# A change to a kernel

A Trainium2 kernel in raw Bass. Each change is traced through the code before it is run; then its result is given, and at the end why.

## The inputs

From the reference program:

~~~python
kernel_name = 'mk_xattn_ffn_d2_seqx_r4_552c55'
~~~

The reference program's inputs, by name, type and shape:

~~~text
x: float32 [4, 512, 256]
ctx_1024: float32 [4, 1601, 256]
mask_BxSxS2_bk1: bool [4, 512, 1601]
L0_xattn_W_kv: float32 [256, 512]
L0_xattn_b_kv: float32 [512]
L0_xattn_W_q: float32 [256, 256]
L0_xattn_b_q: float32 [256]
L0_xattn_W1: float32 [256, 1024]
L0_xattn_b1: float32 [1024]
L0_xattn_W2: float32 [1024, 256]
L0_xattn_b2: float32 [256]
L0_ffn_norm_w: float32 [256]
L0_ffn_gate_w: float32 [8, 256]
L0_ffn_gate_b: float32 [8]
L0_ffn_mlp1_w: float32 [8, 512, 256]
L0_ffn_mlp1_b: float32 [8, 512]
L0_ffn_mlp2_w: float32 [8, 256, 256]
L0_ffn_mlp2_b: float32 [8, 256]
L1_xattn_Wq: float32 [256, 1024]
L1_xattn_Wk: float32 [256, 1024]
L1_xattn_Wv: float32 [256, 1024]
L1_xattn_Wo: float32 [1024, 256]
L1_xattn_bo: float32 [256]
L1_ffn_router_w: float32 [256, 64]
L1_ffn_router_b: float32 [64]
L1_ffn_w1: float32 [64, 256, 64]
L1_ffn_b1: float32 [64, 64]
L1_ffn_w2: float32 [64, 64, 256]
L1_ffn_b2: float32 [64, 256]
L1_ffn_sw1: float32 [2, 256, 512]
L1_ffn_sb1: float32 [2, 512]
L1_ffn_sw2: float32 [2, 512, 256]
L1_ffn_sb2: float32 [2, 256]
~~~

## The kernel

This version passes the check below. Parts that the changes do not touch are left out, as marked.

~~~python
from contextlib import ExitStack
import concourse.bass as bass
from concourse import mybir
F32 = mybir.dt.float32
BF16 = mybir.dt.bfloat16
F32R = mybir.dt.float32r
U8 = mybir.dt.uint8
I32 = mybir.dt.int32
U32 = mybir.dt.uint32
ACT = mybir.ActivationFunctionType
ALU = mybir.AluOpType
AX = mybir.AxisListType
P = 128
B, S, D = 4, 512, 256
S2 = 1601
KD = D // P
QT = S // P
NT = B * QT
S2P = S2 + 1
KT = -(-S2 // P)
KLAST = S2 - (KT - 1) * P
E0, I0 = 8, 256
GR = 2
GT = NT // GR
NB = (GT * P * 2 + E0 * (P - 1)) // P
NCH = -(-NB // 4)
OWN = 14
TABLES = 3 + 8
E1, H1 = 64, 64
ES, HS = 2, 512
TOP1 = 8
NP = E1 // 2
XT_N = NT // 2
# ... lines 34 to 40 stand in the diff
W0 = S2 - WIN
LN_EPS = 1e-5
RMS_EPS = 1.1920928955078125e-07
BIG = 3.4028234663852886e38
LIMIT, ALPHA = 7.0, 1.702
MASKED = 3.0e38
SKEW = 80
COLS = {}
ROWS = {}
def _place(table, parts):
    at = 0
    for name, n in parts:
        table[name] = (at, n)
        at += n
    return at
NCOLS = _place(COLS, [("bq", KD), ("bk", KD), ("bv", KD), ("b1", 8), ("mlp1_b", 4 * E0), ("l1_b1", 4 * ES),
# ... lines 57 to 62 left out
def build_program(nc, x, ctxT, ctx, mask, cols, rows, l0_wqT, l0_wkT, l0_wv, l0_w1, l0_w2, gate_wT,
                  mlp1, mlp2, mlp1_bT, mlp2_b, l1_wp, router_w, l1_w1, l1_w2, l1_b2,
                  x1_w1, x1_w2, x1_b1, out):
    with ExitStack() as ctx_all:
        def sem(name):
            return ctx_all.enter_context(nc.semaphore(name))
        def keep(name, shape, dt=F32):
# ... lines 70 to 72 left out
            def sb(name, shape, dt=F32):
                return stack.enter_context(nc.sbuf_tensor(name, shape, dt))
# ... lines 75 to 79 left out
        R = keep("R", [P, NROWS])
        stT, sb = arena()
        ZT = sb("ZT", [P, B, 2, KD, S], F32R)
        stT.close()
        stY, sb = arena()
# ... lines 85 to 87 left out
        stU, sb = arena()
# ... lines 89 to 92 left out
        stZ, sb = arena()
        x_m = sb("x_m", [P, XT_N, E1], F32R)
        x_rk = sb("x_rk", [P, XT_N, E1])
        stZ.close()
        stZ, sb = arena()
        x_key = sb("x_key", [P, XT_N, E1])
        stZ.close()
        Z = keep("Z", [P, QT, D])
        st = keep("st", [P, NT, 6])
        mv = keep("mv", [P, NT, 2])
        ve = keep("ve", [P, NT])
        rs = keep("rs", [P, NT])
        ve2 = keep("ve2", [P, 2, QT])
        rs2 = keep("rs2", [P, 2, QT])
        flag = keep("flag", [P, 1], I32)
        e_at = keep("e_at", [P, GR, 2, GT], I32)
        e_wk = keep("e_wk", [P, NT, 2])
        fl_a = keep("fl_a", [P, NT])
        fl_b = keep("fl_b", [P, NT])
        fl_s = keep("fl_s", [P, 2])
# ... lines 113 to 120 stand in the diff
            return R[:, ROWS[name][0]:ROWS[name][0] + ROWS[name][1]]
        stR, sb = arena()
        e_tri = sb("e_tri", [P, P])
        e_ones = sb("e_ones", [P, P])
        b_lg = sb("b_lg", [P, QT, E0])
        b_top = sb("b_top", [P, QT, 8])
        b_ix = sb("b_ix", [P, QT, 8], U32)
        b_if = sb("b_if", [P, QT, 2])
        b_d = sb("b_d", [P, NT])
        e_own = [sb(f"e_own{k}", [P, NT, E0]) for k in range(2)]
        e_c = sb("e_c", [P, 4, 4 + GT, E0])
        e_ac = sb("e_ac", [P, B, 2, QT])
        e_sel = sb("e_sel", [P, 2, GT, E0])
        e_pf = sb("e_pf", [P, 2, GT])
        e_iota = sb("e_iota", [P, 24], I32)
# ... lines 136 to 147 left out
        stW, sb = arena()
# ... lines 149 to 151 left out
        stA, sb = arena()
# ... lines 153 to 177 left out
        stB, sb = arena()
        memM["w1"].append([sb(f"m_w1{h}1", [P, KD, 512], F32R) for h in range(2)])
        memM["w2"].append([sb(f"m_w2{h}1", [P, 4, D], F32R) for h in range(2)])
# ... lines 181 to 200 left out
        stD, sb = arena()
        d_w1r, d_w2r = sb("d_w1r", [P, KD, 512]), sb("d_w2r", [P, 4, D])
        stD.close()
        stD, sb = region("x_gap_below", AT_GAP)
        x_zero = sb("x_zero", [P, D])
        stD.close()
        stD, sb = region("x_k_below", AT_GAP)
        x_k = [[sb(f"x_k{j}0", [P, XT_N, TOP1])[:, :, :] for j in range(3)]]
        stD.close()
        stD, sb = region("x_c_below", AT_C)
# ... lines 211 to 213 left out
        stD, sb = region("x_stage_below", AT_C)
# ... lines 215 to 218 left out
        stD, sb = region("x_b_below", AT_B)
# ... lines 220 to 228 left out
        x_top8 = sb("x_top8", [P, QT, TOP1])
# ... lines 230 to 233 left out
        stD, sb = region("x_a_below", AT_A)
        x_tri = sb("x_tri", [P, P], F32R)
        x_ones = sb("x_ones", [P, P], F32R)
        x_sign = sb("x_sign", [P, P])
        x_siota = sb("x_siota", [P, P])
        x_ctab = sb("x_ctab", [P, E1])
        x_n = sb("x_n", [P, NP])
        x_col = sb("x_col", [P, 8])
        x_c = sb("x_c", [P, 6, 48])
        x_w = [sb("x_w0", [P, XT_N, E1])]
        x_b1 = sb("x_b1", [NP, P])
        stD.close()
        x_iw = x_w[0][:, 0:2, :].rearrange("p t e -> p (t e)").bitcast(I32)
        x_ic = x_w[0][:, 2, 0:1].bitcast(I32)
        x_one, x_upper = (x_w[0][:, i:i + 2, :].rearrange("p t e -> p (t e)") for i in (4, 6))
        stD, sb = region("d_s1_below", AT_S1)
        d_w1 = [[sb(f"d_w1{h}0", [P, KD, 512], F32R) for h in range(2)]]
# ... lines 251 to 266 stand in the diff
        xt_w1 = sb("xt_w1", [P, NP, KD, P])
        d_h.append([sb(f"d_h{h}1", [P, 4, 512], F32R) for h in range(2)])
        stD.close()
        stD, sb = region("xt_rows_below", AT_S2)
        xt_rows = [sb(f"xt_rows1{i}", [P, TOP1, D]) for i in range(4)]
        xt_rows = [[sb(f"xt_rows0{i}", [P, TOP1, D]) for i in range(2)], xt_rows]
        stD.close()
        stD, sb = region("d_s3_below", AT_S3)
        xt_w2 = sb("xt_w2", [P, NP, D])
        x_w.append(sb("x_w1", [P, XT_N, E1]))
        x_keep1 = sb("x_keep1", [P, 480])
        stD.close()
        stD, sb = region("d_w1_below", AT_S3)
        d_w1.append([sb(f"d_w1{h}1", [P, KD, 512], F32R) for h in range(2)])
        d_w2.append([sb(f"d_w2{h}1", [P, 4, D], F32R) for h in range(2)])
        d_wT = [sb(f"d_wT{b}", [E1 + ES, 512]) for b in range(B)]
# ... lines 283 to 287 left out
        def eights(v):
            return v.rearrange("p (i k) -> p i k", k=TOP1)
        x_at = x_kept(0, 64, lambda v: eights(v.bitcast(I32)))
        x_wk = x_kept(64, 64, eights)
        x_thr = x_kept(128, NX, lambda v: v)
        x_xb = x_kept(224, NX, lambda v: v)
        x_of = x_kept(320, NXC, lambda v: v[0:1, :].bitcast(I32))
        x_top = x_kept(416, 64, eights)
# ... lines 296 to 309 left out
        stC, sb = arena()
# ... lines 311 to 323 left out
        c_qk.append([sb(f"c_qk{h}{PG - 1}", [P, 2 * KD, P], F32R) for h in range(2)])
# ... lines 325 to 339 left out
        c_v.append(sb("c_v1", [P, 4, PG * P]))
# ... lines 341 to 349 left out
        stG, sb = arena()
# ... lines 351 to 368 left out
        def each(eng, n, steps, peel=True):
# ... lines 370 to 429 left out
        def ln_high(act, s, b, j, bank):
            parts, ps = ln_places(s, b, j, bank)
            act.wait_ge(LN["turned"], (s * B + b) * 2 + j + 1)
            act.activation(parts[0], ps, ACT.Copy).then_inc(LN["hi"], 1)
# ... lines 434 to 437 left out
        def ln_dve(dve, s, after=None, batches=range(B)):
# ... lines 439 to 445 left out
        def ln_pe(pe, s, after=None, batches=range(B)):
# ... lines 447 to 451 left out
        def ln_act(act, s, after=None, batches=range(B)):
# ... lines 453 to 473 left out
        def a_sync(sp):
# ... lines 475 to 494 left out
            sp.dma_start(R[:, :], rows.partition_broadcast(P)).then_inc(A["wv_in"], 16)
# ... lines 496 to 647 left out
        def a_act(act):
            def product():
                act.wait_ge(A["wp"], 1)
                act.activation(a_w[0][:, 0, :, :], PS[:, 4, :].rearrange("p (k d) -> p k d", k=KD), ACT.Copy
# ... lines 652 to 660 left out
            def context(b, k):
                act.wait_ge(A["ctxT_in"], b * 16 + 16)
                act.activation(a_c[0][:, k, 0:S2], a_cT[:, k, :], ACT.Copy).then_inc(A["ctx_hi"], 1)
            def attended(n):
                act.wait_ge(A["ut"], n + 1)
                act.wait_ge(A["t_out_dve"], min(n + 2, NT) * len(TG))
                act.activation(a_u[0][:, :, n % QT * P:(n % QT + 1) * P],
                               PS[:, 7, 0:KD * P].rearrange("p (k t) -> p k t", k=KD), ACT.Copy).then_inc(A["u_hi"], 1)
# ... lines 669 to 673 left out
            def plain_high(b):
                act.wait_ge(A["nat_in"], b * 32 + 32)
                wait_past(act, A["u"], b * QT)
                for t0, nt in TG:
                    w = P if t0 + nt < KT else KLAST
                    act.activation(a_nat[0][0:w, t0:t0 + nt, :], a_raw_nat[0:w, t0:t0 + nt, :], ACT.Copy
                                   ).then_inc(A["nat_hi"], 1)
            def flags(n):
                b, i = n // QT, n % QT
                act.wait_ge(flag_in, b * 16 + 16)
                for at, into in ((slice(0, W0), fl_a), (slice(W0, S2), fl_b)):
                    act.activation(fl_m[:, i, at], fl_m[:, i, at], ACT.Copy, accum_out=into[:, n:n + 1]
# ... lines 686 to 694 left out
            act.activation(a_w[0][:, 1, :, :], a_raw[:, 2, :, :], ACT.Copy).then_inc(A["w_hi"], 1)
            for n in range(NT):
# ... lines 697 to 711 left out
                for g, (t0, nt) in enumerate(TG):
# ... lines 713 to 716 left out
                    act.activation(a_pt[0][0:w, t0:t0 + nt, :], turned_probabilities(n, g, w), ACT.Copy).then_inc(A["t_out_act"], 1)
# ... lines 718 to 904 left out
        def split_act(act, F, mem):
            def split(g, wpar):
                act.wait_ge(F["w_in"], g * 32 + 32)
                wait_past(act, F["y"], (g - 1) * B)
                act.activation(mem["w1"][wpar][0][:, :, :], mem["w1r"][:, :, :], ACT.Copy).then_inc(F["w1_hi"], 1)
# ... lines 910 to 925 left out
        def dense_high(act, g):
# ... lines 927 to 932 left out
            act.activation(memM["w1"][g][0][:, :, :], memM["w1r"][:, :, :], ACT.Copy).then_inc(M["w1_hi"], 1)
            act.activation(memM["w2"][g][0][:, :, :], memM["w2r"][:, :, :], ACT.Copy).then_inc(M["w2_hi"], 1)
# ... lines 935 to 944 left out
        def high_hidden(eng, F, mem, u, b, m, KTH, ready, source_unit=None):
            eng.wait_ge(ready, (u if source_unit is None else source_unit) * KTH + m + 1)
            wait_past(eng, F["y"], u - 1)
            if eng is nc.scalar:
                i = eng.activation(mem["h"][b % 2][0][:, m, :], mem["hf"][:, m, :], ACT.Copy)
# ... lines 950 to 960 left out
        SP_ = {k: sem("e_" + k) for k in ("w_in", "counted", "planned", "moved0", "moved1", "z_in0", "z_in1",
                                          "b_in", "pre", "t", "zt", "h", "swiglu", "sig", "ht", "ht_out", "y", "y_out",
                                          "stored0", "stored1", "stored2", "stored3")}
        NY = 4
        PL = 16
# ... lines 966 to 972 left out
        def stored_until(eng, q):
            for i in range(NY):
                eng.wait_ge(SP_[f"stored{i}"], 16 * len(range(i, q, NY)))
# ... lines 976 to 1012 left out
        def early_high(act, k, which, i):
# ... lines 1014 to 1019 left out
            act.activation(into[0], raw, ACT.Copy).then_inc(PF["hi"], 1)
# ... lines 1021 to 1030 left out
        def b_sync(sp):
# ... lines 1032 to 1047 left out
            def load_chunk(c):
# ... lines 1049 to 1054 left out
                qs = chunk_blocks(c)
                n0 = qs[0] % NB
                sp.dma_start(e_z[c % 2][:, 0:len(qs), :],
                             zs[c // NCH][n0 * P:(n0 + len(qs)) * P].rearrange("(n p) d -> p n d", p=P)
# ... lines 1059 to 1063 left out
            for q in range(GR * NB):
# ... lines 1065 to 1080 left out
                sp.wait_ge(SP_["y_out"], q + 1)
                sp.dma_start(ys[q // NB][q % NB * P:(q % NB + 1) * P], e_y[q % NY][:, :]).then_inc(SP_[f"stored{q % NY}"], 16)
# ... lines 1083 to 1105 left out
        def combine(dve, b, of=range(2 * QT)):
# ... lines 1107 to 1295 left out
        def mb_act(act):
# ... lines 1297 to 1315 left out
            def turned(q):
# ... lines 1317 to 1319 left out
                act.activation(e_zt[q % 3][:, :, :], PS[:, 0, 0:D].rearrange("p (k t) -> p k t", k=KD), ACT.Copy
                               ).then_inc(SP_["zt"], 1)
            expert = {}
            def prefill(q):
# ... lines 1324 to 1332 left out
                act.activation(PS[:, 2 + q % 2, :], expert_biases(g)[:, bass.ds(expert[q], 1), :].squeeze(1), ACT.Copy
# ... lines 1334 to 1337 left out
            def out_of(q):
                act.wait_ge(SP_["y"], q + 1)
                wait_past(act, SP_[f"stored{q % NY}"], 16 * (q // NY))
                act.activation(e_y[q % NY][:, :], PS[:, 4 + q % 2, 0:D], ACT.Copy).then_inc(SP_["y_out"], 1)
            def prefill_output(q):
# ... lines 1343 to 1349 left out
                else:
                    act.wait_ge(SP_["y_out"], q - 1)
                act.activation(PS[:, 4 + q % 2, 0:D], e_b2[late][:, bass.ds(expert[q], 1), :].squeeze(1), ACT.Copy, scale=ALPHA
# ... lines 1353 to 1370 left out
            act.activation(b_gate[0][:, :, :], b_gate_raw[:, :, :], ACT.Copy).then_inc(BR["w_hi"], 1)
# ... lines 1372 to 1464 left out
        def mb_dve(dve):
# ... lines 1466 to 1593 left out
            def tick(q):
# ... lines 1595 to 1618 left out
                for k, part in enumerate([(0, 0, 2), (0, 2, 4), (0, 4, 6), (0, 6, 8)]):
                    if q == 28 + k:
                        combine(dve, 0, range(*part[1:]))
# ... lines 1622 to 1702 left out
        XR = {k: from_zero("x_" + k) for k in (
            "piece", "out", "top", "at", "keys", "wk", "staged", "fill0", "fill1", "scat00", "scat01", "scat10", "scat11")}
        XR |= {"const": (A["qp"], 8), "zero": (A["nb"], 16), "rw_in": (M["w_in"], 64), "rw_hi": (M["w1_hi"], 2),
               "rw_lo": (M["w_lo"], 4), "nm": (A["qp_lo"], 8), "exp": (A["u_hi"], 16), "w": (A["u_lo"], 16),
               "m": (A["o_lo"], 8), "own": (A["csum"], 20), "plan": (A["ctx_lo"], 8), "own_of": (A["nat_lo"], 16),
               "rank": (A["w_lo"], 4), "pos": (A["w_hi"], 2)}
        XT = {"tab": (A["w_in"], 32), "zin0": (A["wv_in"], 32), "zin1": (A["ctxT_in"], 64), "zin2": (A["nat_in"], 128),
              "t": (A["s"], 16), "zt": (A["t_out_act"], 64), "w1c": (A["qp_hi"], 8), "z": (A["u"], 16), "silu": (A["exp"], 32),
              "h": (A["t_out_dve"], 64), "y": (A["ut"], 16), "y_out": (A["norm"], 16), "sum": (A["own"], 64),
              "stored0": (SP_["stored0"], 192), "stored1": (SP_["stored1"], 192), "stored2": (SP_["stored2"], 176),
              "stored3": (SP_["stored3"], 176), "rows0": (SP_["moved0"], 768), "rows1": (SP_["moved1"], 256),
              "rows2": (XR["scat00"][0], 4 * TOP1 * 16), "rows3": (XR["scat01"][0], 4 * TOP1 * 16),
              "b2_in": (SP_["b_in"], 48), "b1_in": (SP_["w_in"], 256), "one": (A["pad"], 4), "wt": (A["o"], 8),
              "wt_out": (A["o_hi"], 8)}
        def wait_from(eng, later, value):
# ... lines 1718 to 1724 stand in the diff
            for g in range(2):
                wait_from(sp, XR[f"fill{g}"], FILLS * 16)
            wait_from(sp, XR["wk"], 1)
            sp.dma_start(memD["w1r"][:, :, :], l1_w1[0].rearrange("(k p) n -> p k n", p=P)).then_inc(DM["w_in"], 16)
            sp.dma_start(memD["w2r"][:, :, :], l1_w2[0].rearrange("(k p) n -> p k n", p=P)).then_inc(DM["w_in"], 16)
        def d_first_pool(pool):
            pool.wait_ge(DM["w_in"], 32)
            pool.tensor_copy(memD["w1"][0][0][:, :, :], memD["w1r"][:, :, :]).then_inc(DM["w1_hi"], 1)
            pool.tensor_copy(memD["w2"][0][0][:, :, :], memD["w2r"][:, :, :]).then_inc(DM["w2_hi"], 1)
        def d_first_low(dve, layer):
            dve.wait_ge(DM[f"w{layer}_hi"], 1)
            dve.tensor_tensor(memD[f"w{layer}"][0][1][:, :, :], memD[f"w{layer}r"][:, :, :],
                              memD[f"w{layer}"][0][0][:, :, :].bitcast(F32), ALU.subtract).then_inc(DM["w_lo"], 1)
# ... lines 1738 to 1747 stand in the diff
            sp.dma_start(x_b1[:, :], x1_b1).then_inc(XT["b1_in"][0], 16)
        def x_zero_pool(pool):
            pool.memset(x_zero[:, :], 0.0).then_inc(XR["zero"][0], 1)
        CONSTS = 16
        def x_constants(pool):
            H = P // 2
            pool.memset(x_one, 1.0).then_inc(XR["const"][0], 1)
            pool.memset(x_sign[:, 0:H], 1.0).then_inc(XR["const"][0], 1)
            pool.memset(x_sign[:, H:P], -1.0).then_inc(XR["const"][0], 1)
            pool.memset(x_c[:, :, :], 0.0).then_inc(XR["const"][0], 1)
            pool.iota(x_iw[:, :], [[1, P]], base=0, channel_multiplier=0).then_inc(XR["const"][0], 1)
            pool.iota(x_ic[:, :], [[0, 1]], base=0, channel_multiplier=1).then_inc(XR["const"][0], 1)
            wait_from(pool, XR["const"], 6)
            pool.affine_select(out=x_upper, in_=x_one, compare_op=ALU.is_gt, fill=0.0,
                               base=0, pattern=[[1, P]], channel_multiplier=-1).then_inc(XR["const"][0], 1)
# ... lines 1763 to 1776 left out
        def x_router_act(act):
            wait_from(act, XR["rw_in"], 16)
            act.activation(x_rw[0][:, :, :], x_rw_raw[:, :, :], ACT.Copy).then_inc(XR["rw_hi"][0], 1)
# ... lines 1780 to 1793 left out
        def x_logits_out(act, b, bank):
            wait_from(act, XR["piece"], x_count(b, 0) + 1)
            if b >= 2:
                for i in range(2):
                    wait_from(act, XR[f"scat0{i}"], 4 * TOP1 * 16)
# ... lines 1799 to 1809 left out
        def x_logits_in(dve, b, bank):
            wait_from(dve, XR["piece"], x_count(b, 1) + 1)
            wait_from(dve, XR["exp"], b * QT)
            if b % 2 == 1:
                dve.tensor_copy(x_rk[:, 0:QT, :], PS[:, bank, QT * E1:].rearrange("p (i e) -> p i e", e=E1)
# ... lines 1815 to 1866 left out
        def x_ranks(pe, g, bank):
            wait_from(pe, XR["out"], g * PIECES + 4)
            wait_from(pe, XR["m"], 2 * g + 2)
            x_ranks_of(pe, range(QT, XT_N), PS[:, bank, 0:QT * E1])
            for j in range(XT_N):
                last = pe.matmul(PS[:, bank, QT * E1:(QT + 1) * E1], x_ones[:, :], x_m[:, j, :], start=j == 0,
                                 stop=j == XT_N - 1)
            last.then_inc(XR["piece"][0], 1)
        def x_ranks_in(dve, g, bank):
            wait_from(dve, XR["piece"], g * PIECES + 5)
            dve.tensor_copy(x_rk[:, QT:, :], PS[:, bank, 0:QT * E1].rearrange("p (t e) -> p t e", e=E1)
# ... lines 1878 to 1880 left out
        def x_starts(dve, g):
            s = g * PL_N
# ... lines 1883 to 1888 left out
            dve.tensor_scalar(x_cp[:, :], x_cq[:, :], BIG23, None, ALU.add).then_inc(XR["plan"][0], 1)
            wait_from(dve, XR["plan"], s + 3)
            dve.tensor_scalar(x_c[:, 0, 16:48], x_cp[:, :], BIG23, None, ALU.subtract).then_inc(XR["plan"][0], 1)
            for n in range(5):
                wait_from(dve, XR["plan"], s + 4 + n)
                dve.tensor_tensor(x_c[:, n + 1, 16:48], x_c[:, n, 16:48], x_c[:, n, 16 - (1 << n):48 - (1 << n)], ALU.add
                                  ).then_inc(XR["plan"][0], 1)
            wait_from(dve, XR["plan"], s + 9)
            dve.tensor_scalar(x_st[:, :, 0], x_c[:, 5, 15:47], float(P), None, ALU.mult).then_inc(XR["plan"][0], 1)
            dve.scalar_tensor_tensor(x_st[:, :, 1], x_c[:, 5, 15:47], float(P), x_cnt[:, :, 0], ALU.mult, ALU.add
                                     ).then_inc(XR["plan"][0], 1)
        def x_positions(dve, g):
            wait_from(dve, XR["plan"], g * PL_N + PL_N)
            wait_from(dve, XR["rank"], 2 * g + 2)
            dve.tensor_tensor(x_rk[:, :, :], x_rk[:, :, :],
                              x_st[:, :, :].rearrange("p n s -> p (n s)").unsqueeze(1).to_broadcast([P, XT_N, E1]), ALU.add
                              ).then_inc(XR["pos"][0], 1)
            wait_from(dve, XR["pos"], 2 * g + 1)
            dve.tensor_tensor(x_rk[:, :, :], x_rk[:, :, :], x_m[:, :, :].bitcast(F32), ALU.mult).then_inc(XR["pos"][0], 1)
        def x_places(dve, g):
# ... lines 1909 to 1916 stand in the diff
            dve.tensor_scalar(x_ge[:, :], x_c[:, 5, 16:48], x_col[:, 0:1], None, ALU.is_le).then_inc(XR["own_of"][0], 1)
            wait_from(dve, XR["own_of"], s + 1)
            dve.tensor_reduce(x_ow[:, 0:1], x_ge[:, :], AX.X, ALU.add).then_inc(XR["own_of"][0], 1)
            wait_from(dve, XR["own_of"], s + 2)
            dve.tensor_scalar(x_ow[:, 1:2], x_ow[:, 0:1], float(NP - 1), None, ALU.min).then_inc(XR["own_of"][0], 1)
            wait_from(dve, XR["own_of"], s + 3)
            dve.tensor_scalar(x_hot[:, :], x_n[:, :], x_ow[:, 1:2], None, ALU.is_equal).then_inc(XR["own_of"][0], 1)
            wait_from(dve, XR["own_of"], s + 4)
            dve.tensor_tensor_reduce(x_ge[:, :], x_hot[:, :], x_st[:, :, 1], 1.0, 0.0, ALU.mult, ALU.add, x_ow[:, 2:3]
                                     ).then_inc(XR["own_of"][0], 1)
            wait_from(dve, XR["own_of"], s + 5)
            dve.scalar_tensor_tensor(x_ow[:, 3:4], x_col[:, 0:1], -float(P), x_ow[:, 2:3], ALU.mult, ALU.add
                                     ).then_inc(XR["own_of"][0], 1)
            wait_from(dve, XR["own_of"], s + 6)
            dve.tensor_scalar(x_bs[:, :], x_sign[:, :], x_ow[:, 3:4], None, ALU.mult).then_inc(XR["own_of"][0], 1)
        def x_tables(pe, g, bank):
            wait_from(pe, XR["out"], g * PIECES + 5)
            wait_from(pe, XR["own_of"], g * OWN_N + 7)
# ... lines 1935 to 1937 left out
        def x_tables_in(dve, g, bank):
            wait_from(dve, XR["piece"], g * PIECES + 6)
            dve.tensor_copy(x_thr[g], PS[:, bank, 0:NX])
            dve.tensor_copy(x_bs[0:1, 0:4 * NXC], PS[0:1, bank, P:P + 4 * NXC]).then_inc(XR["own_of"][0], 1)
            pairs = x_bs[0:1, 0:4 * NXC].rearrange("p (c n) -> p c n", n=4)
            own = g * OWN_N + 7
# ... lines 1944 to 1957 left out
        def x_biases_in(dve, g, bank):
            wait_from(dve, XR["piece"], g * PIECES + 7)
            dve.tensor_copy(x_xb[g], PS[:, bank, 0:NX]).then_inc(XR["out"][0], 1)
        KEYS_N = 31
        def x_keys(dve, g, part):
            n = g * KEYS_N
            full = [P, XT_N, E1]
            key0, temp = x_key[:, :, :], x_rk[:, :, :]
            if part == 0:
# ... lines 1967 to 1969 left out
            if part == 1:
                wait_from(dve, XR["keys"], n + 1)
                for f in range(2):
                    wait_from(dve, XR[f"fill{f}"], FILLS * 16)
                for i in range(XT_N):
                    dve.max(x_k[g][0][:, i, :], x_key[:, i, :]).then_inc(XR["keys"][0], 1)
            if part == 2:
                dve.tensor_tensor(temp, key0, x_w[g][:, :, :], ALU.add).then_inc(XR["keys"][0], 1)
            if part == 3:
                wait_from(dve, XR["keys"], n + 10)
                for i in range(XT_N):
                    dve.max(x_k[g][1][:, i, :], x_rk[:, i, :]).then_inc(XR["keys"][0], 1)
            if part == 4:
                wait_from(dve, XR["keys"], n + 18)
                dve.tensor_tensor(temp, temp, key0, ALU.subtract).then_inc(XR["keys"][0], 1)
            if part == 5:
                wait_from(dve, XR["keys"], n + 19)
                dve.tensor_tensor(temp, x_w[g][:, :, :], temp, ALU.subtract).then_inc(XR["keys"][0], 1)
            if part == 6:
# ... lines 1989 to 1991 left out
            if part == 7:
                wait_from(dve, XR["keys"], n + 22)
                for i in range(XT_N):
                    dve.max(x_k[g][2][:, i, :], x_rk[:, i, :]).then_inc(XR["keys"][0], 1)
            if part == 8:
# ... lines 1997 to 2002 left out
        def x_scatter(pool, g, between=None):
            wait_from(pool, XR["at"], g + 1)
            wait_from(pool, XR[f"fill{g}"], FILLS * 16)
            for i in range(XT_N):
                n = g * XT_N + i
                if i >= 2:
                    wait_from(pool, XR[f"scat{g}{i % 2}"], i // 2 * TOP1 * 16)
                pool.tensor_scalar(x_stage[i % 2][:, :], X[:, n, :], mv[:, n, 0:1], rs[:, n:n + 1], ALU.subtract, ALU.mult
                                   ).then_inc(XR["staged"][0], 1)
                wait_from(pool, XR["staged"], n + 1)
                for k in range(TOP1):
                    pool.indirect_dma_start(zs2[g][:, :], bass.IndirectOffsetOnAxis(ap=x_at[g][:, i, k:k + 1], axis=0),
                                            x_stage[i % 2][:, :], None).then_inc(XR[f"scat{g}{i % 2}"][0], 16)
                if between:
                    between(i)
# ... lines 2018 to 2026 stand in the diff
        def x_rows_in(n):
            g, i = n // XT_N, n % XT_N
            if g == 0:
# ... lines 2030 to 2036 stand in the diff
                    wait_from(pool, XT["sum"], (n - len(xt_rows[g]) + 1) * TOP1)
                for k in range(TOP1):
                    pool.indirect_dma_start(x_rows(n)[:, k, :], None, ys2[g][:, :],
                                            bass.IndirectOffsetOnAxis(ap=x_at[g][:, i, k:k + 1], axis=0)
                                            ).then_inc(x_rows_in(n)[0][0], 16)
        def x_sum(dve, n, k):
            g, i = n // XT_N, n % XT_N
            if k == 0:
                wait_from(dve, *x_rows_in(n))
                wait_from(dve, XR["wk"], g + 1)
            wait_from(dve, XT["sum"], n * TOP1 + k)
            dve.scalar_tensor_tensor(X[:, n, :], x_rows(n)[:, k, :], x_wk[g][:, i, k:k + 1], X[:, n, :], ALU.mult, ALU.add
                                     ).then_inc(XT["sum"][0], 1)
        def d_hidden(pe, u, ms=range(4)):
            g, b = u // B, u % B
# ... lines 2052 to 2057 left out
                wait_from(pe, XT["silu"], GXN)
            for m in ms:
                wait_past(pe, DM["act"], (u - 1) * 4 + m + 1)
                for k in range(KD):
                    last = split_matmul(pe, PS[:, m, :], [w[:, k, m * P:(m + 1) * P] for w in memD["w1"][g % 2]],
                                        [ZT[:, b, h, k, :] for h in range(2)], k == 0, k == KD - 1)
                last.then_inc(DM["h"], 1)
        def d_silu(act, u, ms=range(4)):
            b1 = COLS["l1_b1"][0] + u // B * 4
            if u == FIRST:
                wait_from(act, XT["sum"], XT_N * TOP1)
            for m in ms:
                act.wait_ge(DM["h"], u * 4 + m + 1)
                wait_past(act, DM["h_lo"], (u - 1) * 4 + m + 1)
                act.activation(memD["hf"][:, m, :], PS[:, m, :], ACT.Silu,
                               bias=C[:, b1 + m:b1 + m + 1]).then_inc(DM["act"], 1)
# ... lines 2074 to 2079 stand in the diff
        def four_pairs(eng, at):
            packed = eng.value_load(at, min_val=0, max_val=(1 << 4 * FIELD) - 1)
            return [(packed >> FIELD * j) & (NP - 1) for j in range(4)]
        def d_sync(sp):
            sp.wait_ge(attn_done, 1)
            for k in range(2):
                at = slice(k * NP // 2, (k + 1) * NP // 2)
                sp.dma_start(xt_w1[:, at, :, :], x1_w1[:, at, :, :]).then_inc(XT["tab"][0], 16)
            for k in range(2):
                at = slice(k * NP // 2, (k + 1) * NP // 2)
                sp.dma_start(xt_w2[:, at, :], x1_w2[:, at, :]).then_inc(XT["tab"][0], 16)
            def load_chunk(c):
                g, qs = c // NXC, chunk_tiles(c)
                if c % NXC == 0:
                    x_all_scattered(sp, g)
                if c < 3:
# ... lines 2096 to 2104 stand in the diff
            sp.dma_start(memD["w1r"][:, :, :], l1_w1[1].rearrange("(k p) n -> p k n", p=P)).then_inc(DM["w_in"], 16)
            sp.dma_start(memD["w2r"][:, :, :], l1_w2[1].rearrange("(k p) n -> p k n", p=P)).then_inc(DM["w_in"], 16)
            for q in range(GXN):
# ... lines 2108 to 2115 stand in the diff
            def second(u, tiles=range(QT)):
                g, b = u // B, u % B
                if tiles[0] == 0:
                    pe.wait_ge(DM["h_lo"], u * 4 + 4)
                    if u == 0:
                        pe.wait_ge(DM["w_lo"], 2)
                    if u == FIRST:
                        wait_from(pe, XT["y_out"], GXN)
                    wait_past(pe, x_done[3], u * 2)
                    if g == ES - 1:
                        wait_from(pe, XT["one"], B)
                        wait_from(pe, XT["wt_out"], b + 1)
                        wait_from(pe, XT["b2_in"], 16)
                for i in tiles:
                    o = PS[:, 4 + i // 2, (i % 2) * D:(i % 2 + 1) * D]
                    for k in range(4):
# ... lines 2132 to 2143 left out
                last.then_inc(XT["wt"][0], 1)
            def turned(q):
                c, n = chunk_at(q)
                if q == 0:
                    pe.wait_ge(DM["act"], FIRST * 4)
                if n == 0:
                    wait_from(pe, XT[f"zin{c % 3}"], (c // 3 + 1) * 16)
                if q < 3:
                    wait_from(pe, XT["zt"], q - 1)
                for k in range(KD):
                    last = pe.transpose(PS[:, q % 2, k * P:(k + 1) * P], xt_z[c % 3][:, n, k * P:(k + 1) * P], ident[:, :])
                last.then_inc(XT["t"][0], 1)
            def first(q):
                wait_from(pe, XT["w1c"], q + 1)
                if q < 3:
                    wait_from(pe, XT["zt"], q + 1)
# ... lines 2160 to 2166 stand in the diff
            def owner(q):
                g, n = q // NX, q % NX
                if n == 0:
                    wait_from(pe, XR["out"], g * PIECES + 6)
                if n % 4 == 0:
                    four = four_pairs(pe, x_of[g][0:1, n // 4:n // 4 + 1])
                    for j in range(4):
                        pair[q + j] = four[j]
            def second_of(q):
                if q < 2:
                    wait_from(pe, XT["h"], q + 1)
                    pe.wait_ge(x_done[3], FIRST * 2)
                else:
                    wait_from(pe, XT["y_out"], q - 1)
                pe.matmul(PS[:, 4 + q % 2, 0:D], xt_h[q % 3][:, :], xt_w2[:, bass.ds(pair[q], 1), :].squeeze(1), start=True,
# ... lines 2182 to 2218 left out
                if u + 1 < DU:
                    d_hidden(pe, u + 1)
                if u < FIRST + B:
                    turn_weights(u - FIRST)
                second(u)
        def d_act(act):
            def split(g):
                act.wait_ge(DM["w_in"], g * 32 + 32)
                wait_from(act, XT["y"], GXN)
                act.activation(memD["w1"][g][0][:, :, :], memD["w1r"][:, :, :], ACT.Copy).then_inc(DM["w1_hi"], 1)
                act.activation(memD["w2"][g][0][:, :, :], memD["w2r"][:, :, :], ACT.Copy).then_inc(DM["w2_hi"], 1)
            def weights_out(b):
                wait_from(act, XT["wt"], b + 1)
                act.activation(d_wT[b][0:E1, :], PS[0:E1, 6, :], ACT.Copy).then_inc(XT["wt_out"][0], 1)
            def turned(q):
# ... lines 2234 to 2240 stand in the diff
                g, n = q // NX, q % NX
                if n == 0:
                    wait_from(act, XR["out"], g * PIECES + 6)
                if q == 0:
                    wait_from(act, XT["tab"], 64)
                    act.wait_ge(DM["h_lo"], FIRST * 4)
                if n % 4 == 0:
                    four = four_pairs(act, x_of[g][0:1, n // 4:n // 4 + 1])
                    for j in range(4):
                        pair[q + j] = four[j]
                act.activation(xt_w1c[q % 3][:, :, :], xt_w1[:, bass.ds(pair[q], 1), :, :].squeeze(1), ACT.Copy
                               ).then_inc(XT["w1c"][0], 1)
            def silu(q):
                g, n = q // NX, q % NX
                if n == 0:
# ... lines 2256 to 2297 left out
        def d_dve(dve):
            def add_second(u):
                b = u % B
                dve.wait_ge(DM["y"], u + 1)
                if u >= FIRST:
                    wait_from(dve, XR["staged"], 2 * XT_N)
                if u >= B:
                    dve.wait_ge(x_done[3], (u - B) * 2 + 2)
                if u == DU - 2:
                    wait_from(dve, XT["sum"], (XT_N + 4) * TOP1)
# ... lines 2308 to 2311 left out
            def low(u):
                for m in range(4):
                    low_hidden(dve, DM, memD, u, u, m, 4)
            def split(g):
                for layer in (1, 2):
                    dve.wait_ge(DM[f"w{layer}_hi"], g + 1)
                    dve.tensor_tensor(memD[f"w{layer}"][g][1][:, :, :], memD[f"w{layer}r"][:, :, :],
                                      memD[f"w{layer}"][g][0][:, :, :].bitcast(F32), ALU.subtract).then_inc(DM["w_lo"], 1)
            def mask(q):
                g, n = q // NX, q % NX
                wait_from(dve, XT["silu"], q + 1)
                if n == 0:
                    wait_from(dve, XR["out"], g * PIECES + 7)
                dve.scalar_tensor_tensor(xt_h[q % 3][:, :], x_siota[:, :], x_thr[g][:, n:n + 1], xt_s[q % 3][:, :],
                                         ALU.is_lt, ALU.mult).then_inc(XT["h"][0], 1)
            def out_of(q):
# ... lines 2328 to 2335 stand in the diff
                    x_members(dve, 3, B - 1)
                if q == 2:
                    x_ranks_in(dve, 1, 6)
                    x_starts(dve, 1)
                if q == 3:
                    x_positions(dve, 1)
                    x_places(dve, 1)
                if q == 8:
                    x_weights(dve, 3)
                if q == 10:
                    x_owners(dve, 1)
                if q == 14:
                    x_tables_in(dve, 1, 6)
                if q == 18:
                    x_biases_in(dve, 1, 6)
                if 20 <= q < 20 + 2 * KEY_PARTS and q % 2 == 0:
                    x_keys(dve, 1, (q - 20) // 2)
                at = q - NX - 15
                if 0 <= at < 10 * XT_N and at % 10 < TOP1:
# ... lines 2355 to 2366 left out
            x_marked(dve, 2)
            x_members(dve, 2, B - 1)
            x_weights(dve, 2)
            add_second(1)
            x_logits_in(dve, 3, 6)
            x_greatest(dve, 3)
            x_probabilities(dve, 3)
            x_greatest_eight(dve, 3)
            for q in range(2):
                mask(q)
            for q in range(GXN):
                if q + 2 < GXN:
                    mask(q + 2)
                out_of(q)
                tick(q)
            for b in range(B):
# ... lines 2383 to 2388 stand in the diff
                    add_second(u - 1)
                n = XT_N + u - FIRST - 1
                if n >= XT_N and n < XT_N + 4:
                    dve.wait_ge(x_done[3], 2 * u)
                    for k in range(TOP1):
                        x_sum(dve, n, k)
            add_second(DU - 1)
            dve.wait_ge(x_done[3], 2 * DU)
            for n in range(XT_N + 4, 2 * XT_N):
                for k in range(TOP1):
                    x_sum(dve, n, k)
        bo_added = sem("c_bo_added")
        def add_bo(pool, b):
            pool.wait_ge(LN["z"], (2 * B + b + 1) * QT)
            pool.tensor_tensor(X[:, b * QT:(b + 1) * QT, :], X[:, b * QT:(b + 1) * QT, :],
                               row("bo").unsqueeze(1).to_broadcast([P, QT, D]), ALU.add).then_inc(bo_added, 1)
# ... lines 2405 to 2412 left out
        def c_sync(sp, m, F, fast=False):
# ... lines 2414 to 2550 left out
        def c_act(act, m, F, fast=False):
            if fast:
                for b in range(B):
                    act.wait_ge(F["ctx_in"], 16 * b + 16)
                    act.activation(c_c[0][:, b, :, :], c_cr[:, :, :], ACT.Copy).then_inc(F["ctx_hi"], 1)
            def start(pair):
                act.wait_ge(F["w_in"], pair * 16 + 16)
                wait_past(act, F["y"], pair * B)
                act.activation(m["w"][0][:, :, :], m["wr"][:, :, :], ACT.Copy).then_inc(F["w_hi"], 1)
            def unit(it, b):
                nch = len(chunks(m))
                if not fast:
                    act.wait_ge(F["ctx_in"], it * 16 + 16)
                    wait_past(act, F["y"], it)
                    act.activation(g_c[0][:, :, 0:S2], g_cr[:, :, :], ACT.Copy).then_inc(F["ctx_hi"], 1)
                act.wait_ge(F["q"], it + 1)
                wait_past(act, F["s"], it * 8)
                act.activation(m["q"][0][:, :], PS[:, 4, :], ACT.Copy, scale=-DH ** -0.5).then_inc(F["q_hi"], 1)
                for n, (c0, cw) in enumerate(chunks(m)):
                    act.wait_ge(F["k"], it * nch + n + 1)
                    act.activation(m["k"][0][:, c0:c0 + cw], PS[:, 5, 0:cw], ACT.Copy).then_inc(F["k_hi"], 1)
                def turned(n):
# ... lines 2573 to 2575 left out
                    act.activation(m["pt"][0:kw, n // QT, :, (n % QT) * P:(n % QT + 1) * P],
                                   PS[0:kw, 3, :].rearrange("p (t q) -> p t q", q=P), ACT.Copy
                                   ).then_inc(F["t_out_act"], 1)
                def attended(h, count):
# ... lines 2580 to 2582 left out
                    act.activation(m["u"][0][hs, :], PS[hs, 7, :], ACT.Copy).then_inc(F["u_hi"], 1)
# ... lines 2584 to 2733 left out
        def splits_in(u):
            out = []
            for r in range(1, ROUNDS):
                at = 2 * PG * r
                if at - 5 <= u < at - 1:
                    out.append(("qk", PG * r + u - (at - 5)))
                if at - 1 <= u < at + 3:
                    out.append(("wo", PG * r + u - (at - 1)))
# ... lines 2742 to 2752 left out
        def w_sync(sp, F):
# ... lines 2754 to 2783 left out
            for r in range(1, ROUNDS):
# ... lines 2785 to 2800 left out
                if r < 3:
                    for part in range(6, FILLS):
                        x_fill(sp, r - 1, part)
# ... lines 2804 to 2812 left out
        def w_pe(pe, F):
            def keys(u):
# ... lines 2815 to 2817 left out
                if u == 0:
                    pe.wait_ge(SP_["y_out"], GR * NB)
# ... lines 2820 to 2959 left out
        def w_act(act, F):
            def high(which, i):
# ... lines 2962 to 2969 left out
                act.activation(into[0], raw, ACT.Copy).then_inc(F["w_hi"], 1)
            def high_values(r, k):
                act.wait_ge(F["wv_in"], 32 * (r + 1))
                act.wait_ge(F["v"], 2 * PG * r)
                act.activation(c_wv[0][:, k, :], c_wv_raw[:, k, :], ACT.Copy).then_inc(F["w_hi"], 1)
            def high_context(ph, k):
# ... lines 2976 to 2978 left out
                act.activation(c_c[ph % 2][0][:, k, :], c_cr[:, k, :], ACT.Copy).then_inc(F["ctx_hi"], 1)
            def high_keys(u):
                act.wait_ge(F["k"], u + 1)
                wait_past(act, F["s"], 2 * QT * (u - 1))
                act.activation(c_k[u % 2][0][:, :], PS[:, BK, 0:WIN], ACT.Copy).then_inc(F["k_hi"], 1)
            def high_queries(u):
                act.wait_ge(F["q"], u + 1)
                wait_past(act, F["s"], 2 * QT * (u - 1))
                act.activation(c_q[u % 2][0][:, :], PS[:, BU, :], ACT.Copy, scale=-DH ** -0.5).then_inc(F["q_hi"], 1)
# ... lines 2988 to 2993 left out
            def turned(s):
                u, i = s // QT, s % QT
                for r in range(2):
# ... lines 2997 to 2999 left out
                    act.activation(c_pt[u % 2][0:KW, :, :, i * P + r * DH:i * P + (r + 1) * DH].rearrange("p h t q -> p (h t) q"),
                                   PS[0:KW, BT + r, :].rearrange("p (g q) -> p g q", q=DH), ACT.Copy
                                   ).then_inc(F["t_out_act"], 1)
            def attended(u):
                act.wait_ge(F["u"], u + 1)
                wait_past(act, F["y"], u)
                act.activation(c_u[0][:, :], PS[:, BU, :], ACT.Copy).then_inc(F["u_hi"], 1)
# ... lines 3007 to 3059 left out
        def w_pool(pool, F):
# ... lines 3061 to 3065 left out
            pool.wait_ge(SP_["y_out"], GR * NB)
# ... lines 3067 to 3091 left out
        def w_dve(dve, F):
# ... lines 3093 to 3146 left out
            def routing(u, i):
# ... lines 3148 to 3187 left out
                for part in range(KEY_PARTS):
                    if (u, i) == (25 + part // 3, (0, 1, 3)[part % 3]):
                        x_keys(dve, 0, part)
# ... lines 3191 to 3253 left out
        def g_sync(sp, m, F):
# ... lines 3255 to 3261 left out
            for g in range(2):
                for part in range(FILLS):
                    x_fill(sp, g, part)
# ... lines 3265 to 3295 left out
        def g_dve(dve, m, F):
# ... lines 3297 to 3321 left out
            for part in range(KEY_PARTS):
                x_keys(dve, 0, part)
# ... lines 3324 to 3349 left out
        def _(sp):
# ... lines 3351 to 3356 left out
            for b in range(B):
                sp.wait_ge(x_done[3], ((ES - 1) * B + b + 1) * 2)
                wait_from(sp, XT["sum"], (b + 1) * QT * TOP1)
# ... lines 3360 to 3394 left out
def kernel(**inp):
# ... lines 3396 to 3412 left out
    rows = np.concatenate([a["L0_xattn_b2"], a["L0_ffn_norm_w"], a["L1_xattn_bo"]])
# ... lines 3414 to 3421 left out
    arrays = {
        "x": a["x"], "ctxT": a["ctx_1024"].transpose(0, 2, 1), "ctx": a["ctx_1024"],
        "mask": a["mask_BxSxS2_bk1"], "cols": cols, "rows": rows,
# ... lines 3425 to 3432 left out
    args = {k: nc.dram_tensor(k, v.shape, mybir.dt.from_np(v.dtype), kind="ExternalInput").ap()
            for k, v in arrays.items()}
    args["out"] = nc.dram_tensor("out", (B, S, D), F32, kind="ExternalOutput").ap()
# ... lines 3436 to 3438 left out
~~~

## The check

Each version is built for the chip and then run in the instruction-level simulator with its race detector on. The run must end, and the outputs must be finite and agree with the reference within bounds. A version can fail by a data race, a semaphore race, a deadlock, NaN or inf, wrong values, a read of memory that it has not written, or a refusal by the build. The simulator fills memory that was never written with NaN and refuses most reads of bytes that still belong to an earlier tile. The race detector takes semaphore waits and drains, with what follows from them, as order. Queue order serves between TensorE's matmuls and transposes, except in the row-tile case below; on another engine it does not order a compute instruction's write after an earlier compute instruction's read, whatever the distance. It also counts as data races, when nothing orders them, two engines on one PSUM bank and 32-partition quadrant, reads included; two matmuls from different row tiles of one tiling mode into one bank and quadrant; and two Pool instructions in which different Q7 cores both read or both write the same 16 partitions, the cores being counted from each operand's start partition. A wait on an engine's compute instruction covers its earlier compute instructions. Most reads of SBUF or PSUM bytes last written under another tensor's name are refused, padding included.

## Change 1, to the kernel above

~~~diff
--- before.py
+++ after.py
@@ -34,7 +34,8 @@
 NX = (XT_N * P * TOP1 + NP * (P - 1)) // P
 GXN = 2 * NX
 NXC = -(-NX // 4)
-NYX = 4
+NX2 = -(-NX // 2)
+NYX = 3
 HEADS, DH = 16, 64
 PAIRS = HEADS // 2
 WIN = S2 // 4
@@ -113,8 +114,8 @@
         PS = ctx_all.enter_context(nc.psum_tensor("PS", [P, 8, 512], F32))
         zs = [nc.dram_tensor(f"zs{g}", [NB * P, D], F32).ap() for g in range(GR)]
         ys = [nc.dram_tensor(f"ys{g}", [NB * P, D], F32).ap() for g in range(GR)]
-        zs2 = [nc.dram_tensor(f"zs2{g}", [NX * P, D], F32).ap() for g in range(2)]
-        ys2 = [nc.dram_tensor(f"ys2{g}", [NX * P, D], F32).ap() for g in range(2)]
+        zs2 = [nc.dram_tensor(f"zs2{g}", [4 * NXC * P, D], F32).ap() for g in range(2)]
+        ys2 = [nc.dram_tensor(f"ys2{g}", [4 * NXC * P, D], F32).ap() for g in range(2)]
         def col(name, j):
             return C[:, COLS[name][0] + j:COLS[name][0] + j + 1]
         def row(name):
@@ -251,16 +252,17 @@
         d_w2 = [[sb(f"d_w2{h}0", [P, 4, D], F32R) for h in range(2)]]
         d_hf = sb("d_hf", [P, 4, 512])
         d_h = [[sb(f"d_h{h}0", [P, 4, 512], F32R) for h in range(2)]]
-        xt_y = [sb(f"xt_y{i}", [P, D]) for i in range(NYX)]
         stD.close()
         stD, sb = region("xt_z_below", AT_S1 + 16384 + 8192)
         xt_z = [sb(f"xt_z{i}", [P, 4, D]) for i in range(3)]
-        xt_zt = [sb(f"xt_zt{i}", [P, KD, P]) for i in range(4)]
+        xt_zt = [sb(f"xt_zt{i}", [P, KD, P]) for i in range(2)]
+        xt_y = [sb(f"xt_y{i}", [P, 2, D]) for i in range(NYX)]
         stD.close()
         stD, sb = region("xt_h_below", AT_S1 + 16384)
         xt_w1c = [sb(f"xt_w1c{i}", [P, KD, P]) for i in range(3)]
         xt_h = [sb(f"xt_h{i}", [P, P]) for i in range(3)]
         xt_s = [sb(f"xt_s{i}", [P, P]) for i in range(3)]
+        xt_zt.append(sb("xt_zt2", [P, KD, P]))
         x_k.append([sb(f"x_k{j}1", [P, XT_N, TOP1])[:, :, :] for j in range(3)])
         stD.close()
         stD, sb = region("d_s2_below", AT_S2)
@@ -1718,7 +1720,7 @@
             if value > 0:
                 eng.wait_ge(later[0], later[1] + value)
         PIECES = 7
-        PL_N, OWN_N = 11, 11
+        PL_N, OWN_N, TOP_N = 11, 11, XT_N + 9
         FIELD = (NP - 1).bit_length()
         BIG23 = float(1 << 23)
         def d_first_sync(sp):
@@ -1738,10 +1740,10 @@
         def x_fill(sp, g, part):
             if g == 0 and part == 0:
                 wait_from(sp, XR["zero"], 1)
-            n0, n1 = part * 12, min(part * 12 + 12, NX)
+            n0, n1 = part * 12, min(part * 12 + 12, 4 * NXC)
             sp.dma_start(zs2[g][n0 * P:n1 * P].rearrange("(n p) d -> p n d", p=P),
                          x_zero[:, :].unsqueeze(1).to_broadcast([P, n1 - n0, D])).then_inc(XR[f"fill{g}"][0], 16)
-        FILLS = -(-NX // 12)
+        FILLS = -(-4 * NXC // 12)
         def x_router_sync(sp):
             sp.dma_start(x_rw_raw[:, :, :], router_w.rearrange("(k p) e -> p k e", p=P)).then_inc(XR["rw_in"][0], 16)
         def x_b1_sync(sp):
@@ -1909,8 +1911,26 @@
             wait_from(dve, XR["pos"], 2 * g + 2)
             for i in range(XT_N):
                 dve.max(x_top[g][:, i, :], x_rk[:, i, :]).then_inc(XR["top"][0], 1)
-            wait_from(dve, XR["top"], (g + 1) * XT_N)
-            dve.tensor_copy(x_at[g], x_top[g]).then_inc(XR["at"][0], 1)
+            top = g * TOP_N + XT_N
+            tile, chunk, at = (x_key[:, h, :].rearrange("p (i k) -> p i k", k=TOP1) for h in range(3))
+            wait_from(dve, XR["top"], top)
+            dve.tensor_scalar(tile, x_top[g], 0.5 - P / 2, 1.0 / P, ALU.add, ALU.mult).then_inc(XR["top"][0], 1)
+            dve.tensor_scalar(at, x_top[g], 4.0, None, ALU.mult).then_inc(XR["top"][0], 1)
+            wait_from(dve, XR["top"], top + 2)
+            dve.tensor_scalar(chunk, tile, BIG23, None, ALU.add).then_inc(XR["top"][0], 1)
+            wait_from(dve, XR["top"], top + 3)
+            dve.tensor_scalar(tile, chunk, BIG23, None, ALU.subtract).then_inc(XR["top"][0], 1)
+            wait_from(dve, XR["top"], top + 4)
+            dve.tensor_scalar(chunk, tile, -1.5, 0.25, ALU.add, ALU.mult).then_inc(XR["top"][0], 1)
+            dve.scalar_tensor_tensor(at, tile, 1.0 - 4 * P, at, ALU.mult, ALU.add).then_inc(XR["top"][0], 1)
+            wait_from(dve, XR["top"], top + 6)
+            dve.tensor_scalar(tile, chunk, BIG23, None, ALU.add).then_inc(XR["top"][0], 1)
+            wait_from(dve, XR["top"], top + 7)
+            dve.tensor_scalar(chunk, tile, BIG23, None, ALU.subtract).then_inc(XR["top"][0], 1)
+            wait_from(dve, XR["top"], top + 8)
+            dve.scalar_tensor_tensor(tile, chunk, 4.0 * (P - 1), at, ALU.mult, ALU.add).then_inc(XR["top"][0], 1)
+            wait_from(dve, XR["top"], top + 9)
+            dve.tensor_copy(x_at[g], tile).then_inc(XR["at"][0], 1)
         def x_owners(dve, g):
             s = g * OWN_N
             wait_from(dve, XR["plan"], g * PL_N + PL_N)
@@ -2018,9 +2038,9 @@
         def x_all_scattered(eng, g):
             for i in range(2):
                 wait_from(eng, XR[f"scat{g}{i}"], XT_N // 2 * TOP1 * 16)
-        def x_stored(eng, q):
+        def x_stored(eng, g):
             for i in range(NYX):
-                wait_from(eng, XT[f"stored{i}"], 16 * len(range(i, q, NYX)))
+                wait_from(eng, XT[f"stored{i}"], 16 * len(range(i, (g + 1) * NX2, NYX)))
         def x_rows(n):
             g, i = n // XT_N, n % XT_N
             return xt_rows[g][i % len(xt_rows[g])]
@@ -2030,7 +2050,7 @@
                 return XT[f"rows{i % 2}"], (i // 2 + 1) * TOP1 * 16
             return XT[f"rows{i % 4}"], ((XT_N // 2 if i % 4 < 2 else 0) + i // 4 + 1) * TOP1 * 16
         def x_gather(pool, g):
-            x_stored(pool, (g + 1) * NX)
+            x_stored(pool, g)
             for i in range(XT_N):
                 n = g * XT_N + i
                 if i >= len(xt_rows[g]):
@@ -2074,6 +2094,12 @@
         def chunk_tiles(c):
             g, a = c // NXC, c % NXC * 4
             return range(g * NX + a, g * NX + min(a + 4, NX))
+        def in_chunk(rows, c):
+            at = c % NXC * 4 * P
+            return rows[c // NXC][at:at + 4 * P].rearrange("(p n) d -> p n d", n=4)
+        def two_at(q):
+            n = q % NX
+            return q // NX * NX2 + n // 2, n % 2, n % 2 == 1 or n == NX - 1
         def chunk_at(q):
             g, n = q // NX, q % NX
             return g * NXC + n // 4, n % 4
@@ -2096,9 +2122,7 @@
                     sp.wait_ge(DM["y"], 1)
                 else:
                     wait_from(sp, XT["t"], chunk_tiles(c - 3)[-1] + 1)
-                n0 = qs[0] % NX
-                sp.dma_start(xt_z[c % 3][:, 0:len(qs), :],
-                             zs2[g][n0 * P:(n0 + len(qs)) * P].rearrange("(n p) d -> p n d", p=P)).then_inc(XT[f"zin{c % 3}"][0], 16)
+                sp.dma_start(xt_z[c % 3][:, 0:len(qs), :], in_chunk(zs2, c)[:, 0:len(qs), :]).then_inc(XT[f"zin{c % 3}"][0], 16)
             for c in range(3):
                 load_chunk(c)
             sp.wait_ge(DM["w_lo"], 2)
@@ -2108,8 +2132,11 @@
                 c, n = chunk_at(q)
                 if n == 0 and c >= 1 and c + 2 < 2 * NXC:
                     load_chunk(c + 2)
-                wait_from(sp, XT["y_out"], q + 1)
-                sp.dma_start(ys2[q // NX][q % NX * P:(q % NX + 1) * P], xt_y[q % NYX][:, :]).then_inc(XT[f"stored{q % NYX}"][0], 16)
+                j, m, last = two_at(q)
+                if last:
+                    wait_from(sp, XT["y_out"], q + 1)
+                    sp.dma_start(in_chunk(ys2, c)[:, n - m:n + 1, :], xt_y[j % NYX][:, 0:m + 1, :]
+                                 ).then_inc(XT[f"stored{j % NYX}"][0], 16)
             wait_from(sp, XT["y"], GXN)
             sp.dma_start(d_b2[:, :], l1_b2).then_inc(XT["b2_in"][0], 16)
         def d_pe(pe):
@@ -2160,7 +2187,7 @@
                 if q == 2:
                     wait_from(pe, XT["silu"], 1)
                 for k in range(KD):
-                    last = pe.matmul(PS[:, 2 + q % 2, 0:P], xt_w1c[q % 3][:, k, :], xt_zt[q % 4][:, k, :], start=k == 0,
+                    last = pe.matmul(PS[:, 2 + q % 2, 0:P], xt_w1c[q % 3][:, k, :], xt_zt[q % 3][:, k, :], start=k == 0,
                                      stop=k == KD - 1)
                 last.then_inc(XT["z"][0], 1)
             pair = {}
@@ -2234,7 +2261,7 @@
                 wait_from(act, XT["t"], q + 1)
                 if q == 0:
                     act.wait_ge(DM["y"], 1)
-                act.activation(xt_zt[q % 4][:, :, :], PS[:, q % 2, 0:D].rearrange("p (k t) -> p k t", k=KD), ACT.Copy
+                act.activation(xt_zt[q % 3][:, :, :], PS[:, q % 2, 0:D].rearrange("p (k t) -> p k t", k=KD), ACT.Copy
                                ).then_inc(XT["zt"][0], 1)
             pair = {}
             def weights_of(q):
@@ -2328,8 +2355,10 @@
                 wait_from(dve, XT["y"], q + 1)
                 if q == 0:
                     dve.wait_ge(DM["y"], FIRST)
-                wait_from(dve, XT[f"stored{q % NYX}"], 16 * (q // NYX))
-                dve.tensor_copy(xt_y[q % NYX][:, :], PS[:, 4 + q % 2, 0:D]).then_inc(XT["y_out"][0], 1)
+                j, m, last = two_at(q)
+                if m == 0:
+                    wait_from(dve, XT[f"stored{j % NYX}"], 16 * (j // NYX))
+                dve.tensor_copy(xt_y[j % NYX][:, m, :], PS[:, 4 + q % 2, 0:D]).then_inc(XT["y_out"][0], 1)
             def tick(q):
                 if q == 0:
                     x_marked(dve, 3)
@@ -2383,6 +2412,7 @@
                 wait_from(dve, XT["y"], GXN)
                 dve.memset(d_wT[b][E1:E1 + ES, :], 1.0).then_inc(XT["one"][0], 1)
             split(1)
+            x_stored(dve, 1)
             for u in range(FIRST, DU):
                 low(u)
                 if u > FIRST:
~~~

### Trace

1. The diff, hunk by hunk.
 - Constants: NX2 is new; NYX goes from 4 to 3.
 - `zs2`/`ys2` grow to 4*NXC*P rows.
 - `xt_y` becomes three [P,2,D] buffers and moves to `xt_z_below`; `xt_zt` keeps two buffers there and gains a third in `xt_h_below`.
 - TOP_N is new; `x_fill` and FILLS use 4*NXC.
 - `x_places` computes a permuted row index into `x_at`, with temporaries in `x_key`.
 - `x_stored` counts pairs; `x_gather` calls it per group.
 - `in_chunk` and `two_at` are new; chunk loads use the new row layout.
 - SP stores two tiles at a time.
 - `xt_zt` indices become q%3 on PE and ACT.
 - `out_of` writes `xt_y[j%3][:, m, :]`.
 - DVE gets `x_stored(dve, 1)` after `split(1)`.

2. Constants. XT_N=8 and NP=32, so NX=(8192+4064)//128=95, GXN=190, NXC=24, 4*NXC=96, NX2=48. FILLS was ceil(95/12)=8 and is ceil(96/12)=8, so every FILLS*16 wait keeps its value. The last part fills tiles 84 to 95, inside the enlarged tensor.

3. Space. `xt_z_below` starts at AT_S1+24576 and holds 12288+2048+6144=20480 bytes, ending at AT_S1+45056. The old `d_s1` ended there too: 8192+8192+8192+16384+4096=45056. In `xt_h_below`, 3072+1536+1536+1024+768=7936 bytes fit the 8192 of `d_hf`. No new overlap arises beyond that extent.

4. Does `xt_y[0]` collide with `d_h`? It lies at offset 38912 to 40960, the m=3 slice of the low half of `d_h[0]`. `out_of(0)` waits `DM["y"], FIRST`, so the earlier units' matmuls have read it. Before `low(FIRST)` rewrites it, `x_stored(dve, 1)` waits 16*32 on each of three semaphores, covering all 96 stores. Both ends are closed.

5. Does `xt_zt[2]` collide with `d_hf`? ACT writes it in `turned(2)`. `weights_of(0)` waits `DM["h_lo"], FIRST*4`, which would cover DVE's reads of `d_hf`. The loops that place `turned(2)` against `weights_of(0)`, and PE's `first(q-3)` against `turned(q)`, are left out. The printed lines prove no fault; this stays open.

6. Stores. q=0 gives j=0, m=0, not last; q=1 gives j=0, m=1, last, so slices 0:2 are stored. q=94 gives n=94, j=47, m=0, last, and the chunk slice is 2:3. q=95 gives j=48, m=0; q=189 gives j=95, m=0, last. DVE waits stored[j%3] >= 16*(j//3) when m is 0, so each slot has one DMA in flight. For group 0, `x_stored` asks 16*16 on each semaphore; j=48 is written only after stored0 reaches that value, so no later store can stand in for an earlier one. SP's wait for `y_out` q+1 covers both tiles. Before each chunk load in the loop, the store ending at q-1 is already handled. No cycle appears.

7. Row layout. `in_chunk` places tile t=4c+n, row p, at 512c+4p+n, which equals 4*pos-511t+508c for pos=128t+p. The code's coefficients 4.0, 1.0-4*P=-511 and 4.0*(P-1)=508 match. The algebra is right if t and c are exact integers.

8. Are they exact? The code forms `tile`=(pos-63.5)/128, adds BIG23 in one instruction and subtracts it in another, so the sum is rounded to fp32 when stored. BIG23 is 2^23. Above it the fp32 spacing is 1; just below it the spacing is 0.5. The trick therefore needs a non-negative addend. Middle trip: pos=700 gives 4.97, rounds to 5; chunk (5-1.5)/4=0.875 rounds to 1; the index is 2800-2555+508=753, and 512+4*60+1=753. That is correct.

9. Tile 0 makes the addend negative. For t=0, the chunk line `chunk, tile, -1.5, 0.25` gives -0.375. 2^23-0.375=8388607.625 lies between 8388607.5 and 8388608 and stores as 8388607.5. Subtracting gives chunk=-0.5, not 0. The index becomes 4*pos-254. For pos=32 the tile value is -0.246, which rounds to 0, so the index is 128-254=-126; pos=63 gives -2; pos=64 gives 2 where 256 was due.

10. Lowest positions: pos=0 gives -0.496, which stores as 2^23-0.5, so tile=-0.5. Then chunk=(-2.0)/4=-0.5, and the index is 0+255.5-254=1.5, not an integer. Tiles 1, 2 and 3 give -0.125, 0.125 and 0.375, which all round to 0; only tile 0 is broken.

11. Is tile 0 in use? `x_st[:, :, 0]` takes `x_c[:, 5, 15:47]`, whose first entry is the zeroed column 15, so pair 0 starts at 0. Before the change `x_at` was a plain copy of `x_top` into a tensor of NX*P rows, so positions are row numbers from 0. With 8192 assignments over 32 pairs, pair 0 holds about 256 rows; positions 32 to 63 are occupied unless that pair is almost empty.

12. Consequence. `x_scatter` uses `x_at[g][:, i, k:k+1]` on axis 0 of `zs2[g]`, with no bounds argument. Rows -126 to -2 lie before the tensor. `x_gather` uses the same indices on `ys2`. If negative rows were somehow tolerated, positions 64 to 127 would still land on rows 2 to 254, which belong to tile 2, so tokens would overwrite each other and meet another pair's weights.

13. Remaining operands. `x_key[:, h, :]` is 64 wide and splits into 8 by 8, matching `x_top`. Each dependent instruction waits the preceding count: top+2, +3, +4, +6, +7, +8, +9. TOP_N=17 matches eight maxima and nine steps. `x_key` is rewritten later by `x_keys`, whose opening lines are left out.

14. Weighing. The rounding fault is fixed by arithmetic on every schedule. Its first meeting point is the indirect scatter to negative rows, ahead of any output comparison. Wrong values are the alternative if the simulator wraps the index. The forecast is an out-of-bounds access, with wrong values second.

Verdict before the run: it reads memory that it has not written, or goes out of bounds (chance of passing: 6 in 100).

### Result

The version failed with a data race.

~~~text
RaceCondition: Single-core race (core 0)
WRITE(zs20) without proper synchronization with prior op WRITE(zs20) that updates x_scat00 to 112, but this WRITE only waited on x_scat00 >= 0. Both are SDMA packets (numbered per (queue, engine) ring, over the whole run, in the order their producers registered them): prior is packet #70 on SWDGE queue 0 (qPoolDynamic) engine 15; current is packet #71 on SWDGE queue 0 (qPoolDynamic) engine 9: different SDMA engines of one queue, and nothing but a waited semaphore orders packets across engines. Remedy: wait the earlier DMA's semaphore before issuing the later one, or keep every packet of one de [cut]
Prior Instruction I-1227 :  PL DMACopy out=[dt.float32@zs20_set:[[256, 12288], [1, 256]]] in=[dt.float32@x_stage0_set:[[256, 128], [1, 256]], dt.int32@R_set+6:[[768, 128], [1, 1]], R[Pool_last_index_1225]] queue=qPoolDynamic mode=Copy oob_is_err=True cce_op=AluOpType.bypass single_packet=False ant_dge_precooked=False  update:S[x_scat00]+=16
Current Instruction I-1230 :  PL DMACopy out=[dt.float32@zs20_set:[[256, 12288], [1, 256]]] in=[dt.float32@x_stage0_set:[[256, 128], [1, 256]], dt.int32@R_set+7:[[768, 128], [1, 1]], R[Pool_last_index_1228]] queue=qPoolDynamic mode=Copy oob_is_err=True cce_op=AluOpType.bypass single_packet=False ant_dge_precooked=False  update:S[x_scat00]+=16
~~~

## Why change 1 failed

Another version passed the same check. Against the failing version:

~~~diff
--- before.py
+++ after.py
@@ -1912,21 +1912,21 @@
             for i in range(XT_N):
                 dve.max(x_top[g][:, i, :], x_rk[:, i, :]).then_inc(XR["top"][0], 1)
             top = g * TOP_N + XT_N
-            tile, chunk, at = (x_key[:, h, :].rearrange("p (i k) -> p i k", k=TOP1) for h in range(3))
+            tile, chunk, at = (x_rk[:, h, :].rearrange("p (i k) -> p i k", k=TOP1) for h in range(3))
             wait_from(dve, XR["top"], top)
             dve.tensor_scalar(tile, x_top[g], 0.5 - P / 2, 1.0 / P, ALU.add, ALU.mult).then_inc(XR["top"][0], 1)
             dve.tensor_scalar(at, x_top[g], 4.0, None, ALU.mult).then_inc(XR["top"][0], 1)
             wait_from(dve, XR["top"], top + 2)
-            dve.tensor_scalar(chunk, tile, BIG23, None, ALU.add).then_inc(XR["top"][0], 1)
+            dve.tensor_scalar(chunk, tile, 1.5 * BIG23, None, ALU.add).then_inc(XR["top"][0], 1)
             wait_from(dve, XR["top"], top + 3)
-            dve.tensor_scalar(tile, chunk, BIG23, None, ALU.subtract).then_inc(XR["top"][0], 1)
+            dve.tensor_scalar(tile, chunk, 1.5 * BIG23, None, ALU.subtract).then_inc(XR["top"][0], 1)
             wait_from(dve, XR["top"], top + 4)
             dve.tensor_scalar(chunk, tile, -1.5, 0.25, ALU.add, ALU.mult).then_inc(XR["top"][0], 1)
             dve.scalar_tensor_tensor(at, tile, 1.0 - 4 * P, at, ALU.mult, ALU.add).then_inc(XR["top"][0], 1)
             wait_from(dve, XR["top"], top + 6)
-            dve.tensor_scalar(tile, chunk, BIG23, None, ALU.add).then_inc(XR["top"][0], 1)
+            dve.tensor_scalar(tile, chunk, 1.5 * BIG23, None, ALU.add).then_inc(XR["top"][0], 1)
             wait_from(dve, XR["top"], top + 7)
-            dve.tensor_scalar(chunk, tile, BIG23, None, ALU.subtract).then_inc(XR["top"][0], 1)
+            dve.tensor_scalar(chunk, tile, 1.5 * BIG23, None, ALU.subtract).then_inc(XR["top"][0], 1)
             wait_from(dve, XR["top"], top + 8)
             dve.scalar_tensor_tensor(tile, chunk, 4.0 * (P - 1), at, ALU.mult, ALU.add).then_inc(XR["top"][0], 1)
             wait_from(dve, XR["top"], top + 9)
@@ -2135,7 +2135,7 @@
                 j, m, last = two_at(q)
                 if last:
                     wait_from(sp, XT["y_out"], q + 1)
-                    sp.dma_start(in_chunk(ys2, c)[:, n - m:n + 1, :], xt_y[j % NYX][:, 0:m + 1, :]
+                    sp.dma_start(in_chunk(ys2, c)[:, n - m:n - m + 2, :], xt_y[j % NYX][:, :, :]
                                  ).then_inc(XT[f"stored{j % NYX}"][0], 16)
             wait_from(sp, XT["y"], GXN)
             sp.dma_start(d_b2[:, :], l1_b2).then_inc(XT["b2_in"][0], 16)
~~~

The cause is the rounding through `BIG23` (2^23). Below 2^23 the fp32 spacing is 0.5, so a negative addend can come back as -0.5. For positions 0 to 31 both `tile` and `chunk` become -0.5, and the index becomes 4*pos+1.5. Converted to an integer, that is a row belonging to tile 2. Positions 32 to 63 give rows -126 to -2, and 64 to 127 give rows of tile 2. The map is no longer one-to-one.

`x_scatter` issues its eight `indirect_dma_start` calls for one `i` with no wait between them. The message names the pair at `R_set+6` and `R_set+7`, that is k=6 and k=7 of i=0; `x_scat00` at 112 is 7*16. `dve.max` should put the smallest positions in column 7, so the shared row likely comes from tile 0. The row numbers are not printed.

The same unwaited loop stands in the passing kernel, where distinct indices kept the writes apart. `1.5 * BIG23` keeps the sums where the spacing is 1, so it cures the fault. The rule is the message's: only a waited semaphore orders packets across engines. The Trainium skill's DMA page likewise says nothing orders DMAs across the 16 engines. A chip would be harmed: rows sent to one destination overwrite each other whatever the order.

The trace in hindsight. Steps 9 to 11 found the faulty arithmetic; step 12 and the ranking in step 14 chose the wrong first consequence. "Its first meeting point is the indirect scatter to negative rows" assumed that positions 32 to 63 appear at once. Tile i=0 has 128*8 = 1024 picks over 64 experts, about 16 each, so the first expert's positions there likely stay below 32. Those give 4*pos+1.5, which is in bounds. Step 10 called 1.5 "not an integer" and never converted it or looked for the tile that owns the row. Step 12 saw that tokens overwrite each other, but did not set this against the loop over k, which has no wait and so makes a shared row a race.

Step 13 checked the shape of `x_key[:, h, :]` and noted a later rewrite by `x_keys`, but did not ask which buffer shares its bytes. `x_m` and `x_key` are each the first buffer of an arena named `stZ`, so they likely share bytes. A read of `x_m` before it is written again would then be refused; whether one occurs lies in lines left out, and this was not run. The passing version uses `x_rk` instead, so it lacks this.

To carry over. When a change computes scatter indices by rounding with a large constant, run the smallest values through it, negative addends included. Then ask which other element owns each resulting row, and in what order the unwaited scatters reach it, before ranking out-of-bounds above a collision.
